# A change to a kernel

A Trainium2 kernel in raw Bass. Each change is traced through the code before it is run; then its result is given, and at the end why.

## The inputs

From the reference program:

~~~python
kernel_name = 'mk_gnn_preln_d4_gnn_r16_1c521f'
~~~

The reference program's inputs, by name, type and shape:

~~~text
x: float32 [3125, 256]
src: int32 [103125]
dst: int32 [103125]
edge_attr_18: float32 [103125, 18]
edge_attr_64: float32 [103125, 64]
edge_type_8: int32 [103125]
edge_weight: float32 [103125]
L0_gnn_Wqkv: float32 [256, 512]
L0_gnn_bqkv: float32 [512]
L0_gnn_Wk_rpe: float32 [18, 128]
L0_gnn_bk_rpe: float32 [128]
L0_gnn_Wq_rpe: float32 [18, 128]
L0_gnn_bq_rpe: float32 [128]
L1_gnn_Wq: float32 [256, 256]
L1_gnn_bq: float32 [256]
L1_gnn_Wk: float32 [256, 256]
L1_gnn_bk: float32 [256]
L1_gnn_Wv: float32 [256, 256]
L1_gnn_bv: float32 [256]
L1_gnn_We: float32 [64, 32]
L1_gnn_be: float32 [32]
L1_gnn_Wo: float32 [256, 256]
L1_gnn_bo: float32 [256]
L1_gnn_ln1_g: float32 [256]
L1_gnn_ln1_b: float32 [256]
L1_gnn_ln2_g: float32 [256]
L1_gnn_ln2_b: float32 [256]
L1_gnn_W1: float32 [256, 1024]
L1_gnn_b1: float32 [1024]
L1_gnn_W2: float32 [1024, 256]
L1_gnn_b2: float32 [256]
L1_gnn_alpha: float32 [1]
L1_gnn_beta: float32 [1]
L2_gnn_weight: float32 [8, 256, 256]
L2_gnn_gamma: float32 [256]
L2_gnn_beta: float32 [256]
L3_gnn_W: float32 [256, 256]
L3_gnn_attn_l: float32 [4, 64]
L3_gnn_attn_r: float32 [4, 64]
L3_gnn_bias: float32 [256]
~~~

## The kernel

This version passes the check below. Parts that the changes do not touch are left out, as marked.

~~~python
from contextlib import ExitStack, contextmanager
import concourse.bass as bass
from concourse import mybir
F32 = mybir.dt.float32
BF16 = mybir.dt.bfloat16
I32 = mybir.dt.int32
ALU = mybir.AluOpType
ACT = mybir.ActivationFunctionType
AX_X = mybir.AxisListType.X
P = 128
N, DIM, E = 3125, 256, 103125
BN = P - 2
NB = -(-N // BN)
# ... lines 14 to 27 left out
TB = -(-T // P)
# ... lines 29 to 32 left out
BIG = 1e30
DEN_EPS = 1e-16
GROUP = 5
MOST_HEADS = 16
GROUPS = NB // GROUP
# ... lines 38 to 55 left out
            def sbuf(name, shape, dt=F32):
                return ctx.enter_context(nc.sbuf_tensor(f"{label}_{name}", shape, dt))
            @staticmethod
            def sem(name):
                s = nc.alloc_semaphore(f"{label}_{name}")
                sems.append(s)
                return s
# ... lines 63 to 68 left out
def bc(ap, n):
    return ap.unsqueeze(len(ap.shape)).to_broadcast([*ap.shape, n])
# ... lines 71 to 81 left out
                def link(ins):
                    n[0] += 1
                    ins.then_inc(pool_step, 1)
                    pool.wait_ge(pool_step, n[0])
# ... lines 86 to 119 left out
    ps = C.psum
# ... lines 121 to 125 left out
    H = projected.shape[1]
    FA = A["edge_attr_64"].shape[1]
    HALF = G // 2
    KV = kv0.shape[1]
# ... lines 130 to 152 left out
        weight = ph.sbuf("weight", [P, TI])
# ... lines 154 to 200 left out
        shift = ph.sbuf("shift", [P, 1])
# ... lines 202 to 213 left out
        weights_in = ph.sem("weights_in")
        dve_step = ph.sem("dve_step")
        made = [0]
        def link(dve, ins):
            made[0] += 1
            ins.then_inc(dve_step, 1)
            dve.wait_ge(dve_step, made[0])
# ... lines 221 to 236 left out
            def _(act):
                fill_blank(act, by_src)
# ... lines 239 to 312 left out
            def _(pool):
                pool.memset(x[96:P], 0.0).then_inc(x_cleared, 1)
                pool.wait_ge(x_cleared, 1)
                pool.memset(x[:, NB - 1, :], 0.0).then_inc(x_cleared, 1)
# ... lines 317 to 344 left out
            def _(sp):
                full = (NB - 1) * BN
                sp.wait_ge(x_cleared, 2)
                sp.dma_start(x[0:BN, 0:NB - 1, :], A["x"][0:full].rearrange("(b p) w -> p b w", p=BN)).then_inc(x_in, 16)
                sp.dma_start(x[0:LAST, NB - 1, :], A["x"][full:N]).then_inc(x_in, 16)
                sp.dma_start(qkv_w[:], A["L0_gnn_Wqkv"].rearrange("(k p) n -> p k n", p=P)).then_inc(weights_in, 16)
                sp.dma_start(qkv_b[:], A["L0_gnn_bqkv"].rearrange("(o n) -> o n", o=1).to_broadcast([P, QW + KV])).then_inc(weights_in, 16)
# ... lines 352 to 568 left out
            def vector(dve, j, b, tail):
                u = b % 2
                if not opening(j, b, 2):
                    dve.wait_ge(next_used, at(j, b)(1, 0) - 1)
                position_ones(dve, keys_of[1], next_hi[:, u], next_lo[:, u], bass.ds(at(j, b)(G, 0), G), next_ready)
# ... lines 574 to 654 left out
            def _(dve):
                lay_out(dve, by_dst, ps[0:NB, TABLE, P:2 * P], 1)
                dve.wait_ge(weights_in, 32)
                dve.wait_ge(x_in, 32)
                dve.tensor_scalar(qkv_b[:, 0:QW], qkv_b[:, 0:QW], QSCALE, None, ALU.mult)
            @block.tensor
            def _(pe):
                lay_out_sums(pe, 1)
# ... lines 663 to 665 left out
        shift_ready = ph.sem("shift_ready")
# ... lines 667 to 788 left out
            def _(pe):
                for i, K in enumerate(keys_of):
                    pe.wait_ge(cont_step, 2 * i + 2)
                    for k in range(TB):
                        last = pe.matmul(ps[:, 2 * i + k // 4, P * (k % 4):P * (k % 4) + P],
                                         K.order.cont_key[:, k:k + 1].to_broadcast([P, P]), C.ident[:], start=True, stop=True)
                    last.then_inc(cont_rows, 1)
class Consts:
    pass
def make_constants(nc, ctx):
    def sb(name, shape, dt=F32):
        return ctx.enter_context(nc.sbuf_tensor(name, shape, dt))
    C = Consts()
    C.psum = ctx.enter_context(nc.psum_tensor("banks", [P, 8, 512], F32))
    C.ident, C.ident_b = sb("ident", [P, P]), sb("ident_b", [P, P], BF16)
    C.lower, C.upper = sb("lower", [P, P]), sb("upper", [P, P])
    C.ones, C.to_next = sb("ones", [P, P]), sb("to_next", [P, P])
    C.zeros_b = sb("zeros_b", [P, P], BF16)
    C.iota, C.iota_i, C.iota_b = sb("iota", [P, P]), sb("iota_i", [P, P], I32), sb("iota_b", [P, P], BF16)
    C.columns, C.minus_p = sb("columns", [P, 2, P]), sb("minus_p", [P, 1])
    C.far_blank = sb("far_blank", [P, DIM + 2 * MOST_HEADS])
    C.far_blanked = nc.alloc_semaphore("far_blanked")
    return C
def make_order(nc, ctx, label, attrs, width, **words):
    def sb(name, shape, dt=F32):
        return ctx.enter_context(nc.sbuf_tensor(f"{label}_{name}", shape, dt))
    O = Order(label, attrs, width, **words)
    O.rec = nc.dram_tensor(f"{label}_records", (EP, width), F32, kind="Internal").ap()
# ... lines 817 to 820 left out
    O.blanked = nc.alloc_semaphore(f"{label}_blanked")
# ... lines 822 to 825 left out
def edge_layer(nc, C, L, label, tab, q, acc, weights):
    kind, H, O, koff = L.kind, L.heads, L.order, L.koff
    MW, OW, ps = L.msg_width, L.out_width, C.psum
# ... lines 829 to 831 left out
    HG = G * H
    dh = DIM // H
    QW = L.q_width
# ... lines 835 to 887 left out
        run_max = ph.sbuf("run_max", [HG, P])
# ... lines 889 to 904 left out
        weights_in = ph.sem("weights_in")
# ... lines 906 to 1180 left out
                def exponentials(j, b):
                    act.wait_ge(below_done, at(j, b)(1, 1))
                    act.activation(expo[:], below[:], ACT.Exp).then_inc(exp_done, 1)
# ... lines 1184 to 1405 left out
def relation_sums(nc, C, O, label, tab, acc):
# ... lines 1407 to 1409 left out
    ps = C.psum
    BUFS = BUFS2
# ... lines 1412 to 1434 left out
        rows = ph.sbuf("rows", [P, BUFS, G, DIM])
# ... lines 1436 to 1515 left out
class Parts:
    def __init__(self, ph, L, far_dram):
        H, OW = L.heads, L.out_width
        self.far_dram = far_dram
        self.conts = ph.sbuf("conts", [P, TB, OW])
        self.same = ph.sbuf("same", [P, TRI, P])
        self.sums = ph.sbuf("sums", [P, TB, OW])
        self.dump_i = ph.sbuf("dump_i", [P, TB], I32)
        self.dump = ph.sbuf("dump", [P, TB])
        self.at_last = ph.sbuf("at_last", [P, TB])
# ... lines 1526 to 1536 stand in the diff
        self.conts_in = ph.sem("conts_in")
        self.max_turned = ph.sem("max_turned")
        self.row_ready = ph.sem("row_ready")
        self.conts_scaled = ph.sem("conts_scaled")
# ... lines 1541 to 1543 left out
        self.conts_ready = ph.sem("conts_ready")
        self.node_step = ph.sem("node_step")
# ... lines 1546 to 1556 stand in the diff
        self.max_row = sbuf("max_row", [H, TB * P])
        self.run_max = sbuf("run_max", [H, TB * P])
        self.factor = sbuf("factor", [P, TB, H])
# ... lines 1560 to 1562 left out
def same_column(k, i):
# ... lines 1564 to 1571 stand in the diff
            last = pe.matmul(C.psum[:, FAR_BANKS[k % len(FAR_BANKS)], 0:L.msg_width], S.same[:, same_column(k, i), :],
                             S.conts[:, i, 0:L.msg_width], start=(i == 0), stop=(i == k))
        last.then_inc(S.conts_summed, 1)
def move_parts(act, C, L, S):
    for k in range(TB):
        act.wait_ge(S.conts_summed, k + 1)
        act.copy(S.sums[:, k, 0:L.msg_width], C.psum[:, FAR_BANKS[k % len(FAR_BANKS)], 0:L.msg_width]).then_inc(S.sums_ready, 1)
def store_parts(pool, C, S):
    pool.wait_ge(C.far_blanked, 16 * len(C.far_tables))
    pool.wait_ge(S.node_step, 3)
    for k in range(TB):
        pool.wait_ge(S.sums_ready, k + 1)
        pool.indirect_dma_start(S.far_dram, bass.IndirectOffsetOnAxis(ap=S.row_i[:, k:k + 1], axis=0), S.sums[:, k, :], None
                                ).then_inc(S.far_out, 16)
def load_parts(sp, S):
    sp.wait_ge(S.far_out, 16 * TB)
# ... lines 1588 to 1594 stand in the diff
                             ).then_inc(S.node_step, 1)
    dve.wait_ge(S.node_step, 1)
    dve.scalar_tensor_tensor(out=S.spare[:], in0=S.of_node[:], scalar=0.0, in1=S.dump[:], op0=ALU.is_equal, op1=ALU.mult
                             ).then_inc(S.node_step, 1)
    dve.wait_ge(S.node_step, 2)
    dve.scalar_tensor_tensor(out=S.row_i[:], in0=S.of_node[:], scalar=-1.0, in1=S.spare[:], op0=ALU.add, op1=ALU.add
                             ).then_inc(S.node_step, 1)
def members(g):
# ... lines 1603 to 1637 stand in the diff
    own, far = home[:, group_of(g), :], S.far[:, group_of(g), :]
    heads = lambda t: t[:, :, 0:DIM].rearrange("p b (h d) -> p b h d", h=H)
    dve.wait_ge(S.conts_scaled, 1 + 2 * g + 2)
    dve.tensor_tensor(heads(own), heads(own), bc(S.dens[:, 0], dh), ALU.mult).then_inc(done, 1)
    dve.tensor_tensor(heads(far), heads(far), bc(S.dens[:, 1], dh), ALU.mult).then_inc(done, 1)
# ... lines 1643 to 1649 stand in the diff
        pass
    @staticmethod
    def gpsimd(pool):
# ... lines 1653 to 1658 stand in the diff
        pass
def split_parts(nc, C, L, ph, S, beside=Alone):
    H, O, MW, OW, ps = L.heads, L.order, L.msg_width, L.out_width, C.psum
    dh = DIM // H
    with ph.block() as block:
        @block.gpsimd
        def _(pool):
            pool.memset(S.conts[:, TB - 1, :], 0.0).then_inc(S.cleared, 1)
# ... lines 1667 to 1675 stand in the diff
            sp.wait_ge(S.cleared, 1)
            sp.dma_start(S.conts[:, 0:TB - 1, 0:OW],
# ... lines 1678 to 1683 stand in the diff
            for k in range(TB):
                last = pe.transpose(ps[0:H, k // 4, P * (k % 4):P * (k % 4) + P], S.conts[:, k, MW:MW + H], C.ident[:])
            last.then_inc(S.max_turned, 1)
            pe.wait_ge(S.row_ready, 1)
# ... lines 1688 to 1698 stand in the diff
            def link(ins):
# ... lines 1700 to 1726 stand in the diff
            link(dve.tensor_tensor(node, node, O.cont_all[:], ALU.mult))
# ... lines 1728 to 1733 stand in the diff
        self.stats = ph.sbuf(f"{name}_stats", [P, NB, 6])
        self.moments = ph.sbuf(f"{name}_moments", [P, NB, 2])
        self.root = ph.sbuf(f"{name}_root", [P, 3, NB])
        self.shift = ph.sbuf(f"{name}_shift", [P, NB])
        self.measured = ph.sem(f"{name}_measured")
        self.root_done = ph.sem(f"{name}_root_done")
        self.shift_ready = ph.sem(f"{name}_shift_ready")
# ... lines 1741 to 1746 left out
        last = dve.bn_aggr(out=M.moments[:, b, :], in_=M.stats[:, b, :])
# ... lines 1748 to 1759 left out
def join_and_project(nc, C, L, label, far_dram, home, x, tables, x_kept, h_kept, ln, weights, key_bias, q_scale, heads):
    ps, O = C.psum, L.order
    KV = 2 * DIM
    TURNED = 2
    KV_BANK, Q_BANK = (4, 6), (5, 7)
    with phase(nc, label) as ph:
        S = Parts(ph, L, far_dram)
# ... lines 1767 to 1770 left out
        weight = ph.sbuf("weight", [P, 2, KV + DIM])
# ... lines 1772 to 1782 stand in the diff
        h_ready = ph.sem("h_ready")
        h_stored = ph.sem("h_stored")
        hn_ready = ph.sem("hn_ready")
        turned = ph.sem("turned")
# ... lines 1787 to 1792 left out
        class Weights:
# ... lines 1794 to 1803 left out
            def tensor(pe):
                pe.wait_ge(vectors_in, 32)
                pe.wait_ge(weights_in, 112)
                for bank, cols in ((KV_BANK[0], slice(0, KV)), (Q_BANK[0], slice(KV, KV + DIM))):
                    for k in range(2):
                        last = pe.matmul(ps[:, bank, 0:cols.stop - cols.start], offset[:, k:k + 1].to_broadcast([P, P]), weight[:, k, cols],
                                         start=(k == 0), stop=(k == 1))
# ... lines 1811 to 1823 stand in the diff
                dve.tensor_tensor(bias[:, KV:KV + DIM], ps[:, Q_BANK[0], 0:DIM], bias[:, KV:KV + DIM], ALU.add).then_inc(bias_step, 1)
                dve.wait_ge(bias_step, 2)
                keys = bias[:, 0:DIM].rearrange("p (h d) -> p h d", h=heads)
                dve.tensor_tensor(keys, keys, key_more[:].unsqueeze(1).to_broadcast([P, heads, DIM // heads]), ALU.add).then_inc(bias_step, 1)
                dve.tensor_scalar(bias[:, KV:KV + DIM], bias[:, KV:KV + DIM], q_scale, None, ALU.mult).then_inc(bias_step, 1)
        S.split_tiles(L, ph.sbuf)
        split_parts(nc, C, L, ph, S, Weights)
# ... lines 1831 to 1837 stand in the diff
                    pool.wait_ge(h_ready, GROUP * g + GROUP)
                    pool.dma_start(h_kept[:, group_of(g), :], h[:, g % 2]).then_inc(h_stored, 16)
                pool.wait_ge(x_stored, 16 * GROUPS)
# ... lines 1841 to 1847 stand in the diff
                for u in range(3):
                    sp.wait_ge(stored[u], 16 * len(range(u, NB, 3)))
            @block.tensor
            def _(pe):
# ... lines 1852 to 1858 left out
                def multiply(b):
# ... lines 1860 to 1863 left out
                    for k in range(2):
                        pe.matmul(ps[:, KV_BANK[b % 2], :], hn_t[:, b % 2, k, :], weight[:, k, 0:KV], start=(k == 0), stop=(k == 1))
# ... lines 1866 to 1874 stand in the diff
                    for i in range(GROUP):
# ... lines 1876 to 1879 left out
            def _(act):
                def copy_turned(t, i):
# ... lines 1882 to 1884 left out
                    act.wait_ge(turned, b + 1)
# ... lines 1886 to 1897 stand in the diff
                    if inside:
                        roots(act, M1, g)
                    copy_turned(t, 3)
                    if inside:
                        act.wait_ge(M1.shift_ready, 2 * g + 2)
# ... lines 1903 to 1908 left out
                    if inside:
                        roots(act, M2, g)
                        act.wait_ge(M2.shift_ready, 2 * g + 2)
                        if g >= 2:
                            act.wait_ge(turned, GROUP * (g - 1))
                        for i, b in enumerate(members(g)):
                            act.activation(hn[:, g % 2, i, :], h[:, g % 2, i, :], ACT.Identity, bias=M2.shift[:, b:b + 1],
                                           scale=M2.root[:, 2, b:b + 1]).then_inc(hn_ready, 1)
# ... lines 1917 to 1923 stand in the diff
                    b = GROUP * (t - 1) + i
                    dve.wait_ge(mult_done, b + 1)
                    if b >= 3:
                        dve.wait_ge(stored[b % 3], 16 * (b // 3))
                    dve.tensor_tensor(stage[:, b % 3, :], ps[:, KV_BANK[b % 2], :], bias[:, 0:KV], ALU.add).then_inc(staged, 1)
                    dve.wait_ge(x_stored, 16 * (b // GROUP) + 16)
                    dve.tensor_tensor(x[:, b, :], ps[:, Q_BANK[b % 2], 0:DIM], bias[:, KV:KV + DIM], ALU.add).then_inc(q_kept, 1)
                for t in range(GROUPS + 1):
# ... lines 1932 to 1953 stand in the diff
                            dve.wait_ge(h_ready, b + 1)
                            measure(dve, M2, b, h[:, g % 2, i, :])
                        variances(dve, M2, g)
                    evacuate(t, 4)
                    if inside:
                        shifts(dve, M2, g)
# ... lines 1960 to 1963 left out
def join_and_forward(nc, C, L, label, far_dram, home, x, rel, x_kept, h_kept, out_w, out_b, alpha_dram, ln, w1, b1, w2, b2, beta_dram, rel_w):
    ps, O = C.psum, L.order
    FB = w1.shape[1] // P
# ... lines 1967 to 1971 left out
    RESULT = (4, 7)
    CHUNK_BANK = (7, 5, 6, 4)
    SLOTS = 6
    with phase(nc, label) as ph:
        S = Parts(ph, L, far_dram)
        M1, M2 = Norm(ph, "affine"), Norm(ph, "relu")
        weight_o, bias_o = ph.sbuf("weight_o", [P, 2, DIM]), ph.sbuf("bias_o", [P, DIM])
        weight1, bias1 = ph.sbuf("weight1", [P, 2, FB * P]), ph.sbuf("bias1", [P, FB])
        weight2, bias2 = ph.sbuf("weight2", [P, FB, DIM]), ph.sbuf("bias2", [P, DIM])
        weight_r = ph.sbuf("weight_r", [P, 2, R * DIM])
        alpha, beta = ph.sbuf("alpha", [P, 1]), ph.sbuf("beta", [P, 1])
        gain, offset = ph.sbuf("gain", [P, 2]), ph.sbuf("offset", [P, 2])
        y = ph.sbuf("y", [P, 2, GROUP, DIM])
        turned_t = ph.sbuf("turned_t", [P, 3, 2, P])
        vectors_in = ph.sem("vectors_in")
        weights_in = ph.sem("weights_in")
        relations_in = ph.sem("relations_in")
        offset_done = ph.sem("offset_done")
        weights_scaled = ph.sem("weights_scaled")
        bias_ready = ph.sem("bias_ready")
# ... lines 1992 to 1997 left out
        bias_added = ph.sem("bias_added")
# ... lines 1999 to 2012 left out
        class Weights(Alone):
            @staticmethod
            def sync(sp):
                with nc.allow_non_contiguous_dma(reason="vectors with an element per row of the weights"):
                    for tile, v in ((gain, ln[0]), (offset, ln[1])):
                        sp.dma_start(tile[:], v.rearrange("(k p) -> p k", p=P)).then_inc(vectors_in, 16)
                    sp.dma_start(bias1[:], b1.rearrange("(f p) -> p f", p=P)).then_inc(vectors_in, 16)
                for tile, v in ((alpha, alpha_dram), (beta, beta_dram)):
                    sp.dma_start(tile[:], v.rearrange("(o n) -> o n", o=1).to_broadcast([P, 1])).then_inc(vectors_in, 16)
                for tile, v in ((bias_o, out_b), (bias2, b2)):
                    sp.dma_start(tile[:], v.rearrange("(o n) -> o n", o=1).to_broadcast([P, DIM])).then_inc(vectors_in, 16)
                for tile, w in ((weight1, w1), (weight_o, out_w), (weight2, w2)):
# ... lines 2025 to 2030 stand in the diff
        yn = ph.sbuf("yn", [P, 3, DIM])
        h2 = ph.sbuf("h2", [P, 3, DIM])
        hidden = ph.sbuf("hidden", [P, 2, FB, P])
        stage = ph.sbuf("stage", [P, SLOTS, CHUNK])
        with ph.block() as block:
            @block.gpsimd
            def _(pool):
                def add_bias(g):
# ... lines 2039 to 2052 stand in the diff
                for k in range(2):
                    pool.tensor_scalar(weight1[:, k, :], weight1[:, k, :], gain[:, k:k + 1], None, ALU.mult).then_inc(weights_scaled, 1)
                pool.wait_ge(x_in, 16)
                for g in range(GROUPS):
                    pool.tensor_tensor(x[:, group_of(g), :], x[:, group_of(g), :], bias2[:].unsqueeze(1).to_broadcast([P, GROUP, DIM]), ALU.add
# ... lines 2058 to 2060 left out
                    pool.tensor_tensor(x[:, group_of(g), :], x[:, group_of(g), :], y[:, g % 2], ALU.add).then_inc(xy_ready, 1)
                    if g + 2 < GROUPS:
# ... lines 2063 to 2069 stand in the diff
                for g in range(GROUPS):
                    if g + 2 < GROUPS:
# ... lines 2072 to 2082 left out
            def _(pe):
# ... lines 2084 to 2132 left out
                def chunks(b, t):
                    pe.wait_ge(turned_copied, t + 1)
                    for c in range(CHUNKS):
                        if count["tables"]:
                            pe.wait_ge(staged, CHUNKS * (b - 1) + c + 1)
                        for k in range(2):
                            last = pe.matmul(ps[:, CHUNK_BANK[c], :], turned_t[:, t % 3, k, :], weight_r[:, k, CHUNK * c:CHUNK * c + CHUNK],
# ... lines 2140 to 2158 stand in the diff
                        banks_free()
                        for b in members(g):
# ... lines 2161 to 2186 left out
            def _(act):
# ... lines 2188 to 2195 left out
                def norm_y(b):
                    act.wait_ge(M1.shift_ready, 2 * (b // GROUP) + 2)
                    act.activation(yn[:, b % 3, :], y[:, b // GROUP % 2, b % GROUP, :], ACT.Identity, bias=M1.shift[:, b:b + 1],
                                   scale=M1.root[:, 2, b:b + 1]).then_inc(yn_ready, 1)
                def gelus(b):
                    if b >= 2:
                        act.wait_ge(forward_done, b - 1)
                    for f in range(FB):
                        if f % FH == 0:
                            act.wait_ge(hidden_mult, 2 * b + f // FH + 1)
                        act.activation(hidden[:, b % 2, f, :], ps[:, HIDDEN + f // FH, P * (f % FH):P * (f % FH) + P], ACT.Gelu,
                                       bias=bias1[:, f:f + 1]).then_inc(hidden_ready, 1)
# ... lines 2208 to 2211 left out
                def evacuate(b):
                    for c in range(CHUNKS):
                        n = CHUNKS * b + c
                        act.wait_ge(chunk_done, n + 1)
# ... lines 2216 to 2227 stand in the diff
                            norm_x(first - GROUP)
                            norm_x(first - GROUP + 1)
                        if g < 3:
                            roots(act, M1, g)
                    elif stage_name == "forward":
# ... lines 2233 to 2249 left out
                    elif stage_name == "tables":
                        copy_turned(chunk_done, CHUNKS * first + CHUNKS)
                        for b in members(g):
# ... lines 2253 to 2256 left out
                            evacuate(b)
                            if b == first and 3 <= g + 1 < GROUPS:
                                roots(act, M1, g + 1)
                            if b == first + 1 and g + 1 < GROUPS:
                                norm_y(GROUP * (g + 1))
# ... lines 2262 to 2277 stand in the diff
                            dve.tensor_tensor(y[:, g % 2, i, :], ps[:, RESULT[b % 2], 0:DIM], y[:, g % 2, i, :], ALU.add).then_inc(y_ready, 1)
                        for i, b in enumerate(members(g)):
# ... lines 2280 to 2292 left out
def batch_norm_and_tables(nc, C, label, agg, x, right, feat, gamma_dram, beta_dram, w_dram, att_l_dram, att_r_dram):
    ps = C.psum
    H = att_l_dram.shape[0]
    DH = DIM // H
    WIDE = DIM + 2 * H
# ... lines 2298 to 2306 left out
        weight = ph.sbuf("weight", [P, 2, WIDE])
# ... lines 2308 to 2312 left out
        shift = ph.sbuf("shift", [P, NB])
# ... lines 2314 to 2318 left out
        weights_in = ph.sem("weights_in")
# ... lines 2320 to 2335 left out
        shift_ready = ph.sem("shift_ready")
# ... lines 2337 to 2345 left out
            def _(pool):
                pool.memset(valid[:], 1.0).then_inc(valid_set, 1)
                pool.wait_ge(valid_set, 1)
                pool.affine_select(out=valid[:], in_=valid[:], compare_op=ALU.is_gt, fill=0.0, base=LAST,
                                   pattern=[[0, 1]], channel_multiplier=-1).then_inc(valid_set, 1)
                for b in range(NB):
                    pool.wait_ge(staged, b + 1)
                    pool.tensor_copy(right[:, b, :], stage[:, b % 3, H + DIM:WIDE]).then_inc(right_kept, 1)
# ... lines 2354 to 2418 left out
                def evacuate(b):
                    act.wait_ge(mult_done, b + 1)
                    if b >= 3:
                        act.wait_ge(stored[b % 3], 16 * (b // 3))
                        act.wait_ge(right_kept, b - 2)
                    act.copy(stage[:, b % 3, :], ps[:, PRODUCT + b % 4, 0:WIDE]).then_inc(staged, 1)
# ... lines 2425 to 2499 left out
def combine(nc, C, L, label, far_dram, home, target, bias_dram, out):
    O = L.order
    with phase(nc, label) as ph:
        S = Parts(ph, L, far_dram)
        bias = ph.sbuf("bias", [P, DIM])
        bias_in = ph.sem("bias_in")
        bias_added = ph.sem("bias_added")
        x_added = ph.sem("x_added")
        stored = ph.sem("stored")
        class Bias(Alone):
            @staticmethod
# ... lines 2511 to 2530 stand in the diff
                    sp.dma_start(out[b0 * BN:(b0 + blocks) * BN].rearrange("(b p) w -> p b w", p=BN), target[0:BN, b0:b0 + blocks, :]
# ... lines 2532 to 2551 stand in the diff
                    dve.tensor_tensor(rows, rows, home[:, group_of(g), 0:DIM], ALU.add).then_inc(x_added, 1)
def build(nc, A, out):
    with ExitStack() as ctx:
        C = make_constants(nc, ctx)
        by_src = make_order(nc, ctx, "by_src", 18, 24, one=18, seg=19, lo=20, idx=21)
        by_dst = make_order(nc, ctx, "by_dst", 32, 40, seg=32, lo=33, idx=34, rel=35, weight=36)
        C.orders = (by_src, by_dst)
        x = ctx.enter_context(nc.sbuf_tensor("x", [P, NB, DIM], F32))
        def table(name, rows, cols):
            return nc.dram_tensor(name, (rows, cols), F32, kind="Internal").ap()
        build_constants(nc, C)
        C.ends = table("ends", TB * P, DIM + 2 * MOST_HEADS)
        C.far_tables = [(heads, table(f"far{i}", FAR_ROWS + TB * P, DIM + 2 * heads))
                        for i, heads in enumerate((16, 8, A["L3_gnn_attn_l"].shape[0]))]
# ... lines 2566 to 2568 left out
        L = Layer(0, H0, by_src, P, P)
        with nc.sbuf_tensor("acc0", [P, NB, L.out_width], F32) as acc:
# ... lines 2571 to 2576 left out
            x_kept, h_kept = (nc.dram_tensor(name, (P, NB, DIM), F32, kind="Internal").ap() for name in ("x1_kept", "h1_kept"))
            join_and_project(nc, C, L, "tables1", far0, acc, x, kv1, x_kept, h_kept, (A["L1_gnn_ln1_g"], A["L1_gnn_ln1_b"]),
                             [(A[f"L1_gnn_W{c}"], A[f"L1_gnn_b{c}"]) for c in "qkv"], A["L1_gnn_be"], (DIM // H1) ** -0.5, H1)
        L = Layer(1, H1, by_dst, DIM, DIM)
        with nc.sbuf_tensor("acc1", [P, NB, L.out_width], F32) as acc:
# ... lines 2582 to 2589 left out
        L = Layer(3, H3, by_dst, H3, H3)
        with nc.sbuf_tensor("right3", [P, NB, H3], F32) as right:
# ... lines 2592 to 2595 left out
            with nc.sbuf_tensor("acc3", [P, NB, L.out_width], F32) as acc:
# ... lines 2597 to 2619 left out
~~~

## The check

Each version is built for the chip and then run in the instruction-level simulator with its race detector on. The run must end, and the outputs must be finite and agree with the reference within bounds. A version can fail by a data race, a semaphore race, a deadlock, NaN or inf, wrong values, a read of memory that it has not written, or a refusal by the build. The simulator fills memory that was never written with NaN and refuses most reads of bytes that still belong to an earlier tile.

## Change 1, to the kernel above

~~~diff
--- before.py
+++ after.py
@@ -1526,11 +1526,10 @@
         self.of_node, self.spare = ph.sbuf("of_node", [P, TB]), ph.sbuf("spare", [P, TB])
         self.row_i = ph.sbuf("row_i", [P, TB], I32)
         self.far = ph.sbuf("far", [P, NB, OW])
-        self.shift = ph.sbuf("shift", [P, 2, GROUP, H])
-        self.most = ph.sbuf("most", [P, GROUP, H])
+        self.shift = ph.sbuf("shift", [P, 2, NB, H])
+        self.most = ph.sbuf("most", [P, NB, H])
         self.dens = ph.sbuf("dens", [P, 2, GROUP, H])
         self.inverse = ph.sbuf("inverse", [P, 2, GROUP, H])
-        self.scale = ph.sbuf("scale", [P, 2, GROUP, H])
         self.cleared = ph.sem("cleared")
         self.far_cleared = ph.sem("far_cleared")
         self.dump_ready = ph.sem("dump_ready")
@@ -1546,11 +1545,10 @@
         self.conts_summed = ph.sem("conts_summed")
         self.sums_ready = ph.sem("sums_ready")
         self.far_out = ph.sem("far_out")
-        self.far_in = [ph.sem(f"far_in{g}") for g in range(GROUPS)]
+        self.far_in = ph.sem("far_in")
         self.shift_ready = ph.sem("shift_ready")
         self.scale_ready = ph.sem("scale_ready")
         self.post_step = ph.sem("post_step")
-        self.joined = ph.sem("joined")
     def split_tiles(self, L, sbuf):
         H = L.heads
         self.cont_pen = sbuf("cont_pen", [H, TB * P + 1])
@@ -1564,8 +1562,8 @@
     return i * TB - i * (i - 1) // 2 + k - i
 def sum_parts(pe, C, L, S):
     pe.wait_ge(S.same_ready, TB)
-    pe.wait_ge(S.conts_ready, 2)
     for k in range(TB):
+        pe.wait_ge(S.conts_ready, k + 2)
         if k >= len(FAR_BANKS):
             pe.wait_ge(S.sums_ready, k + 1 - len(FAR_BANKS))
         for i in range(k + 1):
@@ -1588,7 +1586,7 @@
     sp.wait_ge(S.far_cleared, 1)
     for g in range(GROUPS):
         rows = S.far_dram[GROUP * g * BN:GROUP * (g + 1) * BN, :]
-        sp.dma_start(S.far[0:BN, group_of(g), :], rows.rearrange("(b p) w -> p b w", p=BN)).then_inc(S.far_in[g], 16)
+        sp.dma_start(S.far[0:BN, group_of(g), :], rows.rearrange("(b p) w -> p b w", p=BN)).then_inc(S.far_in, 16)
 def rows_of_parts(dve, S):
     dve.wait_ge(S.dump_ready, 2)
     dve.scalar_tensor_tensor(out=S.of_node[:], in0=S.at_last[:], scalar=BLANK_SEG, in1=S.at_last[:], op0=ALU.is_lt, op1=ALU.mult
@@ -1603,35 +1601,34 @@
     return range(GROUP * g, GROUP * g + GROUP)
 def group_of(g):
     return slice(GROUP * g, GROUP * g + GROUP)
-def group_exponentials(act, S, g):
-    act.wait_ge(S.shift_ready, 2 * g + 2)
-    if g:
-        act.wait_ge(S.joined, g)
-    act.activation(S.scale[:], S.shift[:], ACT.Exp).then_inc(S.scale_ready, 1)
-def group_maxima(dve, L, S, home, g):
+def exponentials(act, S):
+    act.wait_ge(S.shift_ready, 2)
+    act.activation(S.shift[:], S.shift[:], ACT.Exp).then_inc(S.scale_ready, 1)
+def maxima(dve, L, S, home):
     H, MW = L.heads, L.msg_width
-    own, far = home[:, group_of(g), :], S.far[:, group_of(g), :]
-    dve.wait_ge(S.far_in[g], 16)
-    dve.tensor_tensor(S.most[:], far[:, :, MW:MW + H], own[:, :, MW:MW + H], ALU.max).then_inc(S.post_step, 1)
-    dve.wait_ge(S.post_step, 5 * g + 1)
-    dve.tensor_tensor(S.shift[:, 0], own[:, :, MW:MW + H], S.most[:], ALU.subtract).then_inc(S.shift_ready, 1)
-    dve.tensor_tensor(S.shift[:, 1], far[:, :, MW:MW + H], S.most[:], ALU.subtract).then_inc(S.shift_ready, 1)
+    own, far = home[:, :, MW:MW + H], S.far[:, :, MW:MW + H]
+    dve.wait_ge(S.far_in, 16 * GROUPS)
+    dve.tensor_tensor(S.most[:], far, own, ALU.max).then_inc(S.post_step, 1)
+    dve.wait_ge(S.post_step, 1)
+    dve.tensor_tensor(S.shift[:, 0], own, S.most[:], ALU.subtract).then_inc(S.shift_ready, 1)
+    dve.tensor_tensor(S.shift[:, 1], far, S.most[:], ALU.subtract).then_inc(S.shift_ready, 1)
 def group_scales(dve, L, S, home, has_edges, g):
     H, MW = L.heads, L.msg_width
     own, far = home[:, group_of(g), :], S.far[:, group_of(g), :]
-    made = [5 * g + 1]
+    scale, most = S.shift[:, :, group_of(g), :], S.most[:, group_of(g), :]
+    made = [4 * g + 1]
     def link(ins):
         made[0] += 1
         ins.then_inc(S.post_step, 1)
         dve.wait_ge(S.post_step, made[0])
-    dve.wait_ge(S.scale_ready, g + 1)
-    dve.tensor_tensor(S.dens[:, 0], own[:, :, DIM:MW], S.scale[:, 0], ALU.mult)
-    link(dve.tensor_tensor(S.dens[:, 1], far[:, :, DIM:MW], S.scale[:, 1], ALU.mult))
-    link(dve.scalar_tensor_tensor(out=S.most[:], in0=S.dens[:, 0], scalar=DEN_EPS, in1=S.dens[:, 1], op0=ALU.add, op1=ALU.add))
-    link(dve.reciprocal(S.inverse[:, 0], S.most[:]))
+    dve.wait_ge(S.scale_ready, 1)
+    dve.tensor_tensor(S.dens[:, 0], own[:, :, DIM:MW], scale[:, 0], ALU.mult)
+    link(dve.tensor_tensor(S.dens[:, 1], far[:, :, DIM:MW], scale[:, 1], ALU.mult))
+    link(dve.scalar_tensor_tensor(out=most, in0=S.dens[:, 0], scalar=DEN_EPS, in1=S.dens[:, 1], op0=ALU.add, op1=ALU.add))
+    link(dve.reciprocal(S.inverse[:, 0], most))
     link(dve.tensor_tensor(S.inverse[:, 1], S.inverse[:, 0], bc(has_edges[:, group_of(g)], H), ALU.mult))
-    dve.tensor_tensor(S.dens[:, 0], S.scale[:, 0], S.inverse[:, 1], ALU.mult).then_inc(S.conts_scaled, 1)
-    dve.tensor_tensor(S.dens[:, 1], S.scale[:, 1], S.inverse[:, 1], ALU.mult).then_inc(S.conts_scaled, 1)
+    dve.tensor_tensor(S.dens[:, 0], scale[:, 0], S.inverse[:, 1], ALU.mult).then_inc(S.conts_scaled, 1)
+    dve.tensor_tensor(S.dens[:, 1], scale[:, 1], S.inverse[:, 1], ALU.mult).then_inc(S.conts_scaled, 1)
 def group_join(dve, L, S, home, g, done, extra=0):
     H = L.heads
     dh = DIM // H
@@ -1643,7 +1640,6 @@
     dve.wait_ge(done, (3 + extra) * g + 2)
     dve.tensor_tensor(own[:, :, 0:DIM], own[:, :, 0:DIM], far[:, :, 0:DIM], ALU.add).then_inc(done, 1)
     dve.wait_ge(done, (3 + extra) * g + 3)
-    dve.sem_inc(S.joined, 1)
 class Alone:
     @staticmethod
     def sync(sp):
@@ -1653,6 +1649,9 @@
         pass
     @staticmethod
     def tensor(pe):
+        pass
+    @staticmethod
+    def scalar(act):
         pass
     @staticmethod
     def vector(dve):
@@ -1667,9 +1666,7 @@
             pool.iota(S.dump_i[:], pattern=[[P, TB]], base=FAR_ROWS + 1, channel_multiplier=1).then_inc(S.dump_ready, 1)
             pool.wait_ge(S.dump_ready, 1)
             pool.tensor_copy(S.dump[:], S.dump_i[:]).then_inc(S.dump_ready, 1)
-            pool.wait_ge(S.dump_ready, 2)
-            pool.memset(S.far[96:P], 0.0).then_inc(S.far_cleared, 1)
-            pool.wait_ge(S.far_cleared, 1)
+            store_parts(pool, C, S)
             beside.gpsimd(pool)
         @block.sync
         def _(sp):
@@ -1678,6 +1675,7 @@
                          C.ends[0:(TB - 1) * P, 0:OW].rearrange("(b p) w -> p b w", p=P)).then_inc(S.conts_in, 16)
             sp.dma_start(S.conts[0:TLAST, TB - 1, 0:OW], C.ends[(TB - 1) * P:T, 0:OW]).then_inc(S.conts_in, 16)
             beside.sync(sp)
+            load_parts(sp, S)
         @block.tensor
         def _(pe):
             pe.wait_ge(S.conts_in, 32)
@@ -1688,11 +1686,16 @@
             for k in range(TB):
                 last = pe.transpose(ps[:, 2, H * k:H * k + H], S.max_row[:, P * k:P * k + P], C.ident[0:H, 0:H])
             last.then_inc(S.max_turned, 1)
+            sum_parts(pe, C, L, S)
             beside.tensor(pe)
         @block.scalar
         def _(act):
+            act.copy(S.far[96:P].rearrange("p b w -> p (b w)"), C.far_blank[96:P, 0:1].to_broadcast([P - 96, NB * OW])
+                     ).then_inc(S.far_cleared, 1)
             act.wait_ge(S.conts_scaled, 1)
             act.activation(S.factor[:], S.below[:], ACT.Exp).then_inc(S.factor_done, 1)
+            move_parts(act, C, L, S)
+            beside.scalar(act)
         @block.vector
         def _(dve):
             made = [0]
@@ -1700,27 +1703,28 @@
                 made[0] += 1
                 ins.then_inc(S.dve_step, 1)
                 dve.wait_ge(S.dve_step, made[0])
-            link(dve.memset(S.cont_pen[:], -BIG))
+            dve.memset(S.cont_pen[:, 0:1], -BIG)
+            dve.memset(S.cont_pen[:, TB * P:TB * P + 1], -BIG)
             link(dve.tensor_tensor(S.cont_pen[:, 1:TB * P], O.cont_all[0:H, 1:TB * P], O.cont_all[0:H, 0:TB * P - 1], ALU.not_equal))
             link(dve.tensor_scalar(S.cont_pen[:, 1:TB * P], S.cont_pen[:, 1:TB * P], -BIG, None, ALU.mult))
-            dve.wait_ge(S.max_turned, 1)
-            dve.tensor_copy(S.max_row[:, 0:512], ps[0:H, 0, :])
-            link(dve.tensor_copy(S.max_row[:, 512:TB * P], ps[0:H, 1, 0:TB * P - 512]))
-            link(dve.tensor_tensor_scan(S.run_max[:], S.cont_pen[:, 0:TB * P], S.max_row[:], -BIG, ALU.add, ALU.max))
-            dve.tensor_tensor_scan(S.max_row[:, ::-1], S.cont_pen[:, 1:TB * P + 1][:, ::-1], S.run_max[:, ::-1], -BIG,
-                                   ALU.add, ALU.max).then_inc(S.row_ready, 1)
             for i in range(TB):
                 first = same_column(i, i)
                 dve.tensor_scalar(S.same[:, first:first + TB - i, :].rearrange("p k e -> p (k e)"), O.cont_all[:, P * i:TB * P],
                                   O.cont_key[:, i:i + 1], None, ALU.is_equal).then_inc(S.same_ready, 1)
+            dve.wait_ge(S.max_turned, 1)
+            turned_max = ps[0:H, 0:2, :].rearrange("h b e -> h (b e)")[:, 0:TB * P]
+            link(dve.tensor_tensor_scan(S.run_max[:], S.cont_pen[:, 0:TB * P], turned_max, -BIG, ALU.add, ALU.max))
+            dve.tensor_tensor_scan(S.max_row[:, ::-1], S.cont_pen[:, 1:TB * P + 1][:, ::-1], S.run_max[:, ::-1], -BIG,
+                                   ALU.add, ALU.max).then_inc(S.row_ready, 1)
             dve.wait_ge(S.max_turned, 2)
             turned = ps[:, 2, 0:TB * H].rearrange("p (k h) -> p k h", k=TB)
             dve.tensor_tensor(S.below[:], S.conts[:, :, MW:MW + H], turned, ALU.subtract).then_inc(S.conts_scaled, 1)
             dve.tensor_copy(S.sums[:, :, MW:MW + H], turned)
             dve.wait_ge(S.factor_done, 1)
-            v = S.conts[:, :, 0:DIM].rearrange("p k (h d) -> p k h d", h=H)
-            dve.tensor_tensor(v, v, bc(S.factor[:], dh), ALU.mult).then_inc(S.conts_ready, 1)
             dve.tensor_tensor(S.conts[:, :, DIM:MW], S.conts[:, :, DIM:MW], S.factor[:], ALU.mult).then_inc(S.conts_ready, 1)
+            for k in range(TB):
+                v = S.conts[:, k, 0:DIM].rearrange("p (h d) -> p h d", h=H)
+                dve.tensor_tensor(v, v, bc(S.factor[:, k, :], dh), ALU.mult).then_inc(S.conts_ready, 1)
             node = S.node_row[:]
             dve.tensor_tensor(node[:, 0:TB * P - 1], O.cont_all[:, 0:TB * P - 1], O.cont_all[:, 1:TB * P], ALU.not_equal)
             link(dve.memset(node[:, TB * P - 1:TB * P], 1.0))
@@ -1728,6 +1732,7 @@
             by_tile = node.rearrange("p (k e) -> p k e", k=TB)
             link(dve.tensor_tensor(by_tile, by_tile, C.ident[:].unsqueeze(1).to_broadcast([P, TB, P]), ALU.mult))
             link(dve.tensor_reduce(S.at_last[:], by_tile, AX_X, ALU.add))
+            rows_of_parts(dve, S)
             beside.vector(dve)
 class Norm:
     def __init__(self, ph, name):
@@ -1772,11 +1777,13 @@
         bias = ph.sbuf("bias", [P, KV + DIM])
         key_more = ph.sbuf("key_more", [P, DIM // heads])
         gain, offset = ph.sbuf("gain", [P, 2]), ph.sbuf("offset", [P, 2])
+        gain_q = ph.sbuf("gain_q", [P, 2])
         stage = ph.sbuf("stage", [P, 3, KV])
         weights_in = ph.sem("weights_in")
         vectors_in = ph.sem("vectors_in")
         offset_done = ph.sem("offset_done")
         weights_scaled = ph.sem("weights_scaled")
+        gain_ready = ph.sem("gain_ready")
         bias_step = ph.sem("bias_step")
         x_added = ph.sem("x_added")
         x_stored = ph.sem("x_stored")
@@ -1811,13 +1818,19 @@
                 last.then_inc(offset_done, 1)
             @staticmethod
             def gpsimd(pool):
-                pool.wait_ge(offset_done, 1)
+                pass
+            @staticmethod
+            def scalar(act):
+                act.wait_ge(offset_done, 1)
+                act.wait_ge(gain_ready, 1)
                 for k in range(2):
-                    pool.tensor_scalar(weight[:, k, 0:KV], weight[:, k, 0:KV], gain[:, k:k + 1], None, ALU.mult).then_inc(weights_scaled, 1)
-                    pool.tensor_scalar(weight[:, k, KV:KV + DIM], weight[:, k, KV:KV + DIM], gain[:, k:k + 1], q_scale, ALU.mult, ALU.mult
+                    for cols, factor in ((slice(0, KV), gain), (slice(KV, KV + DIM), gain_q)):
+                        act.activation(weight[:, k, cols], weight[:, k, cols], ACT.Identity, bias=C.far_blank[:, 0:1], scale=factor[:, k:k + 1]
                                        ).then_inc(weights_scaled, 1)
             @staticmethod
             def vector(dve):
+                dve.wait_ge(vectors_in, 32)
+                dve.tensor_scalar(gain_q[:], gain[:], q_scale, None, ALU.mult).then_inc(gain_ready, 1)
                 dve.wait_ge(weights_in, 112)
                 dve.wait_ge(offset_done, 1)
                 dve.tensor_tensor(bias[:, 0:KV], ps[:, KV_BANK[0], :], bias[:, 0:KV], ALU.add).then_inc(bias_step, 1)
@@ -1831,7 +1844,6 @@
         with ph.block() as block:
             @block.gpsimd
             def _(pool):
-                store_parts(pool, C, S)
                 for g in range(GROUPS):
                     pool.wait_ge(x_added, 4 * g + 4)
                     pool.dma_start(x_kept[:, group_of(g), :], x[:, group_of(g), :]).then_inc(x_stored, 16)
@@ -1841,7 +1853,6 @@
                 pool.wait_ge(h_stored, 16 * GROUPS)
             @block.sync
             def _(sp):
-                load_parts(sp, S)
                 for b in range(NB):
                     sp.wait_ge(staged, b + 1)
                     sp.dma_start(tables[b * BN:b * BN + BN, :], stage[0:BN, b % 3, :]).then_inc(stored[b % 3], 16)
@@ -1866,9 +1877,9 @@
                     for k in range(2):
                         last = pe.matmul(ps[:, Q_BANK[b % 2], 0:DIM], hn_t[:, b % 2, k, :], weight[:, k, KV:KV + DIM], start=(k == 0), stop=(k == 1))
                     last.then_inc(mult_done, 1)
-                sum_parts(pe, C, L, S)
                 pe.wait_ge(weights_scaled, 4)
                 pe.wait_ge(S.sums_ready, TB)
+                pe.wait_ge(bias_step, 2)
                 for g in range(GROUPS):
                     b0 = GROUP * g
                     turn(b0)
@@ -1886,12 +1897,10 @@
                     if b >= 2:
                         act.wait_ge(mult_done, b - 1)
                     act.copy(hn_t[:, b % 2], ps[:, TURNED + b % 2, 0:2 * P].rearrange("p (k e) -> p k e", k=2)).then_inc(turned_copied, 1)
-                move_parts(act, C, L, S)
+                exponentials(act, S)
                 for t in range(GROUPS + 1):
                     g = t
                     inside = g < GROUPS
-                    if inside:
-                        group_exponentials(act, S, g)
                     copy_turned(t, 0)
                     copy_turned(t, 1)
                     copy_turned(t, 2)
@@ -1917,7 +1926,7 @@
             @block.vector
             def _(dve):
                 dve.wait_ge(bias_step, 4)
-                rows_of_parts(dve, S)
+                maxima(dve, L, S, home)
                 def evacuate(t, i):
                     if t < 1:
                         return
@@ -1932,22 +1941,20 @@
                     g = t
                     inside = g < GROUPS
                     if inside:
-                        group_maxima(dve, L, S, home, g)
                         group_scales(dve, L, S, home, O.has_edges, g)
-                    evacuate(t, 0)
-                    if inside:
                         group_join(dve, L, S, home, g, x_added, 1)
                         rows = x[:, group_of(g), :]
                         dve.tensor_tensor(rows, rows, home[:, group_of(g), 0:DIM], ALU.add).then_inc(x_added, 1)
-                    evacuate(t, 1)
+                    evacuate(t, 0)
                     if inside:
                         dve.wait_ge(x_added, 4 * g + 4)
                         for b in members(g):
                             measure(dve, M1, b, x[:, b, :])
                         variances(dve, M1, g)
-                    evacuate(t, 2)
+                    evacuate(t, 1)
                     if inside:
                         shifts(dve, M1, g)
+                    evacuate(t, 2)
                     evacuate(t, 3)
                     if inside:
                         for i, b in enumerate(members(g)):
@@ -2025,6 +2032,26 @@
                     sp.dma_start(tile[:], w.rearrange("(k p) n -> p k n", p=P)).then_inc(weights_in, 16)
                 load_h(sp, 0)
                 load_h(sp, 1)
+            @staticmethod
+            def gpsimd(pool):
+                pool.wait_ge(vectors_in, 112)
+                pool.wait_ge(weights_in, 48)
+                pool.tensor_scalar(weight_o[:], weight_o[:], alpha[:], None, ALU.mult).then_inc(weights_scaled, 1)
+                pool.tensor_scalar(bias_o[:], bias_o[:], alpha[:], None, ALU.mult).then_inc(weights_scaled, 1)
+                pool.tensor_scalar(bias2[:], bias2[:], beta[:], None, ALU.mult).then_inc(weights_scaled, 1)
+            @staticmethod
+            def tensor(pe):
+                pe.wait_ge(vectors_in, 112)
+                pe.wait_ge(weights_in, 48)
+                for f in range(FB):
+                    for k in range(2):
+                        last = pe.matmul(ps[:, RESULT[0], f:f + 1], weight1[:, k, f * P:f * P + P], offset[:, k:k + 1],
+                                         start=(k == 0), stop=(k == 1))
+                last.then_inc(offset_done, 1)
+            @staticmethod
+            def vector(dve):
+                dve.wait_ge(offset_done, 1)
+                dve.tensor_tensor(bias1[:], ps[:, RESULT[0], 0:FB], bias1[:], ALU.add).then_inc(bias_ready, 1)
         with ExitStack() as split:
             S.split_tiles(L, lambda name, shape: split.enter_context(nc.sbuf_tensor(f"{label}_{name}", shape, F32)))
             split_parts(nc, C, L, ph, S, Weights)
@@ -2039,14 +2066,8 @@
                     pool.wait_ge(h_in[g % 2], 16 * (g // 2) + 16)
                     pool.tensor_tensor(y[:, g % 2], y[:, g % 2], bias_o[:].unsqueeze(1).to_broadcast([P, GROUP, DIM]), ALU.add
                                        ).then_inc(bias_added, 1)
-                pool.wait_ge(vectors_in, 112)
-                pool.wait_ge(weights_in, 48)
-                pool.tensor_scalar(weight_o[:], weight_o[:], alpha[:], None, ALU.mult).then_inc(weights_scaled, 1)
-                pool.tensor_scalar(bias_o[:], bias_o[:], alpha[:], None, ALU.mult).then_inc(weights_scaled, 1)
-                pool.tensor_scalar(bias2[:], bias2[:], beta[:], None, ALU.mult).then_inc(weights_scaled, 1)
                 pool.wait_ge(weights_scaled, 3)
                 add_bias(0)
-                store_parts(pool, C, S)
                 add_bias(1)
                 pool.tensor_scalar(weight2[:], weight2[:], beta[:], None, ALU.mult).then_inc(weights_scaled, 1)
                 pool.wait_ge(offset_done, 1)
@@ -2063,7 +2084,6 @@
                         add_bias(g + 2)
             @block.sync
             def _(sp):
-                load_parts(sp, S)
                 sp.dma_start(x[:], x_kept).then_inc(x_in, 16)
                 for r in range(R):
                     sp.dma_start(weight_r[:, :, r * DIM:r * DIM + DIM], rel_w[r].rearrange("(k p) n -> p k n", p=P)).then_inc(relations_in, 16)
@@ -2140,19 +2160,11 @@
                                              start=(k == 0), stop=(k == 1))
                         last.then_inc(chunk_done, 1)
                     count["tables"] += 1
-                sum_parts(pe, C, L, S)
                 for stage_name, g in stages_of_forward():
                     first, last_block = GROUP * g, GROUP * g + GROUP - 1
                     if stage_name == "out":
                         if g == 0:
                             pe.wait_ge(S.sums_ready, TB)
-                            pe.wait_ge(vectors_in, 112)
-                            pe.wait_ge(weights_in, 48)
-                            for f in range(FB):
-                                for k in range(2):
-                                    last = pe.matmul(ps[:, RESULT[0], f:f + 1], weight1[:, k, f * P:f * P + P], offset[:, k:k + 1],
-                                                     start=(k == 0), stop=(k == 1))
-                            last.then_inc(offset_done, 1)
                             pe.wait_ge(bias_ready, 1)
                             pe.wait_ge(weights_scaled, 3)
                         t = turn_out(first)
@@ -2216,12 +2228,10 @@
                         if n >= SLOTS:
                             act.wait_ge(stored[n % SLOTS], 16 * (n // SLOTS))
                         act.copy(stage[:, n % SLOTS, :], ps[:, CHUNK_BANK[c], :]).then_inc(staged, 1)
-                move_parts(act, C, L, S)
+                exponentials(act, S)
                 for stage_name, g in stages_of_forward():
                     first, last_block = GROUP * g, GROUP * g + GROUP - 1
-                    if stage_name == "join":
-                        group_exponentials(act, S, g)
-                    elif stage_name == "out":
+                    if stage_name == "out":
                         for b in members(g):
                             copy_turned(out_done, b + 1)
                         if g:
@@ -2262,16 +2272,12 @@
                                 norm_y(GROUP * (g + 1) + 1)
             @block.vector
             def _(dve):
-                rows_of_parts(dve, S)
+                maxima(dve, L, S, home)
                 for stage_name, g in stages_of_forward():
                     if stage_name == "join":
-                        group_maxima(dve, L, S, home, g)
                         group_scales(dve, L, S, home, O.has_edges, g)
                         group_join(dve, L, S, home, g, joined_rows)
                     elif stage_name == "out":
-                        if g == 0:
-                            dve.wait_ge(offset_done, 1)
-                            dve.tensor_tensor(bias1[:], ps[:, RESULT[0], 0:FB], bias1[:], ALU.add).then_inc(bias_ready, 1)
                         dve.wait_ge(bias_added, g + 1)
                         for i, b in enumerate(members(g)):
                             dve.wait_ge(out_done, b + 1)
@@ -2511,20 +2517,16 @@
             def sync(sp):
                 sp.dma_start(bias[:], bias_dram.rearrange("(o n) -> o n", o=1).to_broadcast([P, DIM])).then_inc(bias_in, 16)
             @staticmethod
-            def gpsimd(pool):
-                pool.wait_ge(bias_in, 16)
+            def vector(dve):
+                dve.wait_ge(bias_in, 16)
                 for g in range(GROUPS):
                     group = target[:, group_of(g), :]
-                    pool.tensor_tensor(group, group, bias[:].unsqueeze(1).to_broadcast([P, GROUP, DIM]), ALU.add).then_inc(bias_added, 1)
+                    dve.tensor_tensor(group, group, bias[:].unsqueeze(1).to_broadcast([P, GROUP, DIM]), ALU.add).then_inc(bias_added, 1)
         S.split_tiles(L, ph.sbuf)
         split_parts(nc, C, L, ph, S, Bias)
         with ph.block() as block:
-            @block.gpsimd
-            def _(pool):
-                store_parts(pool, C, S)
             @block.sync
             def _(sp):
-                load_parts(sp, S)
                 for g in range(GROUPS):
                     b0, blocks = g * GROUP, GROUP - (g == GROUPS - 1)
                     sp.wait_ge(x_added, 4 * g + 4)
@@ -2532,20 +2534,14 @@
                                  ).then_inc(stored, 16)
                 sp.dma_start(out[(NB - 1) * BN:N], target[0:LAST, NB - 1, :]).then_inc(stored, 16)
                 sp.wait_ge(stored, 16 * (GROUPS + 1))
-            @block.tensor
-            def _(pe):
-                sum_parts(pe, C, L, S)
             @block.scalar
             def _(act):
-                move_parts(act, C, L, S)
-                for g in range(GROUPS):
-                    group_exponentials(act, S, g)
+                exponentials(act, S)
             @block.vector
             def _(dve):
-                rows_of_parts(dve, S)
+                maxima(dve, L, S, home)
                 dve.wait_ge(bias_added, GROUPS)
                 for g in range(GROUPS):
-                    group_maxima(dve, L, S, home, g)
                     group_scales(dve, L, S, home, O.has_edges, g)
                     group_join(dve, L, S, home, g, x_added, 1)
                     rows = target[:, group_of(g), :]
~~~

### Trace

1. Hunks in order.
 - `Parts`: `shift` and `most` grow from GROUP to NB, `scale` is dropped, `far_in` becomes one semaphore, `joined` goes.
 - `sum_parts`: waits `conts_ready` at k + 2. `load_parts`: increments the shared `far_in`.
 - `exponentials` and `maxima` run once over all groups; `group_scales` reads slices of them.
 - `Alone.scalar` is added. In `split_parts`, store, load, sum, move and row computation all enter the first block, the `far` clear moves to ScalarE, `cont_pen` is cleared at its ends only, and the scan reads PSUM banks 0 and 1.
 - `join_and_project`: `gain_q`, `gain_ready`, weight scaling on ScalarE, a wait on `bias_step`, evacuations reordered.
 - `join_and_forward`: the scaling of `weight_o`, `bias_o` and `bias2` and the offset matmul (bank 4) move into the split.
 - `combine`: the bias add moves to VectorE.

2. Space: at H = 16, `shift` goes from 640 to 3200 bytes, `most` from 320 to 1600, and `scale` returns 640. The net is +3200 bytes plus 8 for `gain_q`. The total cannot be formed from the printed lines.

3. `far_in` takes five DMAs of 16. Can a partial sum satisfy its wait? The only wait is `16 * GROUPS` = 80, the complete total, so no early engine completion of another DMA can stand in. This meets the Trainium skill's DMA page, where only the full count means that all data landed.

4. `conts_ready`: the `DIM:MW` multiply gives 1, the k = 0 messages give 2, k = 1 gives 3, the last gives TB + 1. PE waits 2, 3, ..., TB + 1 and reads `conts[:, 0..k]`. Every tile read is covered.

5. `post_step`: `maxima` brings it to 1. `group_scales` has four `link` calls; g = 0 counts 2 to 5, g = 1 starts with `made` = 5, and g = 4 starts at 17 and ends at 21. `4 * g + 1` agrees. `most` slices are overwritten only after `scale_ready`, which ScalarE raises after `shift_ready` 2, so both subtractions have finished with `most`. The in-place Exp is ordered the same way. With `joined` gone, does anything still need it? `shift` is not rewritten after the in-place Exp, and the next group writes `dens` only after `group_join` has waited on `done`.

6. `cont_pen`: columns 0 and TB*P come from memsets, columns 1 to TB*P - 1 from the `not_equal` op; the union is the whole row. The small memsets carry no increment, but later VectorE instructions on that FIFO queue are waited on, and the first scan comes after those waits. The scan takes `cont_pen` from SBUF and `turned_max` from PSUM. One PSUM input is legal under the PSUM page, and the flattened view joins two consecutive 512-word banks. `max_turned` 1 orders the transposes before it. `max_row` is now first written by the second scan, before `row_ready`, and PE waits for that.

7. The `far` clear: `far[96:P]` has 32 partitions starting at 96, copied from `far_blank[96:P, 0:1]`. Its value and that of the zero bias rest on `build_constants`, which is left out; as a blank message column it is consistent with zero. `far_cleared` gates the loads through `sp.wait_ge(S.far_cleared, 1)`, so the overlap at partitions 96 to 125 is ordered.

8. Does the split block form a cycle? Pool's `store_parts` waits for `node_step` 3 (VectorE, `rows_of_parts`) and `sums_ready`. ScalarE's moves wait for PE's sums, which wait for VectorE's `conts_ready`. VectorE waits for `factor_done`, which precedes the moves on ScalarE. Sync performs `beside.sync` before waiting on `far_out`. `beside.vector` in the project needs `offset_done` from PE after the sums; `gain_ready` is raised before that wait, and ScalarE waits for both only after its moves. No edge runs backwards. `row_i` and the maximum columns of `sums` precede `node_step` 3 on VectorE.

9. Weight scaling: ScalarE waits `offset_done`, so PE has read `weight`, and `gain_ready`, so `gain` and `gain_q` exist. Increments are 2 × 2 = 4, matching `weights_scaled` 4. Project `Weights` defines its own `scalar`; the forward and combine classes inherit `Alone.scalar`.

10. PSUM: `beside.tensor` now follows `sum_parts` and writes banks 4 and 5 (project) or 4 (forward), with waits on loaded inputs only, while ScalarE may still be moving the last sums. Is one of those banks in `FAR_BANKS`? The Trainium skill's PSUM page makes a simultaneous access to one bank and quadrant an error. The value of `FAR_BANKS` is left out. The old forward waited `sums_ready` before its bank 4 matmul, but the same wait also protected `turn_out`. The printed lines do not establish an overlap, so this stays the main exposure.

11. Project order: `shifts` now comes before `evacuate(t, 2)`. ScalarE reaches `roots` after `copy_turned(t, 2)`, which needs `mult_done` for block 0 and the turn of block 2. Product banks alternate by b % 2, so block 0 needs only the previous group's evacuations, all finished. `evacuate(t, 1)` needs the product of block 1, likewise free. `copy_turned(t, 3)` needs block 1's product. The printed waits leave no cycle; PE's inner loop is partly left out. `x_stored` for group t - 1 needs `x_added` 4t, reached in the preceding trip.

12. Forward: pool raises `weights_scaled` to 3 in the split, and `add_bias(0)` still waits for 3. `weight1` is scaled only after `offset_done`. `bias1` is updated once, and PE waits `bias_ready`. The freed split tiles are not targets of the new `load_parts` DMA, since `S.far`, `S.sums` and `S.row_i` come from `ph.sbuf`.

13. Combine: VectorE adds the bias after `bias_in` 16, raising `bias_added` to 5, and waits for 5 before adding to `target`. No other engine touches `target` until `x_added`.

14. Weighing: the counts, lifetimes and dependency chains close. The riskiest access is the early offset matmul into banks 4 and 5 beside ScalarE's moves, where the unseen `FAR_BANKS` decides. Among the new accesses that can be settled, the riskiest is the in-place Exp over all groups, closed by `dve.wait_ge(S.scale_ready, 1)`. The forecast is a pass, with a PSUM bank conflict as the leading alternative.

Verdict before the run: it passes the check (chance of passing: 64 in 100).

### Result

The version failed with a semaphore race.

~~~text
SemaphoreRace: Pool (I-16402) increments semaphore 135:tables1_x_stored from 16 to 32 and is not ordered after DVE (I-17000)'s wait for it >= 16, which can be met by Pool (I-16398) (incremented it to 16) and also by this update: on hardware the wait may pass after either.
~~~

## Trying a fix

The message sets Pool's raise of `x_stored` from 16 to 32, the store of group 1, against VectorE's wait for 16. That wait is in `evacuate`, for blocks of group 0 in trip t = 1. Formerly `evacuate(t, 0)` made it before `group_join`, so it preceded `x_added` = 8, for which Pool's second store waits. The change moved `evacuate(t, 0)` behind the join and the `rows` addition. `x_added` can now reach 8 first, leaving both stores in flight on one semaphore. Step 11 checked only for deadlock. A repair must order each store's increment after the previous store's. A wait on Pool before each later store does so for every group and keeps VectorE's new order. The other printed DMA counts in the change wait for full totals.

~~~diff
--- before.py
+++ after.py
@@ -1847,4 +1847,6 @@
                 for g in range(GROUPS):
                     pool.wait_ge(x_added, 4 * g + 4)
+                    if g:
+                        pool.wait_ge(x_stored, 16 * g)
                     pool.dma_start(x_kept[:, group_of(g), :], x[:, group_of(g), :]).then_inc(x_stored, 16)
                     pool.wait_ge(h_ready, GROUP * g + GROUP)
~~~

Store g is issued only after stores 0 to g - 1 have brought `x_stored` to 16 * g, so its increment follows those counted by VectorE's wait. The new wait depends only on stores already issued by Pool, so it closes no cycle and takes no space. The remaining risk is a fault hidden later, in `join_and_forward` or `combine`, or one resting on unseen lines such as the `h_stored` wait. A pass is more likely than not. Chance of passing: 82 in 100.

The patched version passed the check.

The run confirms that ordering Pool's stores of `x` one after another clears the reported race, and that no further fault shows in the check; the patched version was not run on a chip. This cures the fault, and gives up the overlap of consecutive stores of `x` that the change had opened; before the change VectorE's wait kept them apart too. The sentence "A repair must order each store's increment after the previous store's" is too strict: ordering it after VectorE's wait would also do. The cause's "wait for full totals" is false of `dve.wait_ge(stored[b % 3], 16 * (b // 3))`, which counts part; there the next store needs a later `staged`. It is also false of the forward's waits on `h_in[g % 2]` and `stored[n % SLOTS]`, which count part as well; the DMAs that raise those stand in left-out lines, so their order rests on the check.

## Why change 1 failed

The rule: an increment that a wait did not count is safe when it is ordered after the wait, or after the increments that the wait counted. Here it was ordered after neither. Before the change the first held: VectorE made its wait before the join that lets Pool issue the next store. The patch supplies the second.

The results on a chip could go wrong too (not run). The Trainium skill's DMA page says two in-flight DMAs sharing a semaphore can fill the count before the first lands. VectorE could then overwrite group 0 of `x` while its store still reads it.

The trace in hindsight. Step 11 stopped short: "`x_stored` for group t - 1 needs `x_added` 4t, reached in the preceding trip." That sentence is true, but it tests only whether the wait can be met, not whether another store could meet it. Step 3 had asked exactly that question of `far_in`, with the DMA rule, but step 11 did not repeat it for `x_stored`.

The printed diff showed it: `evacuate(t, 0)` moves below `group_join` and the `x_added` add, and Pool's loop holds only `x_added` and `h_ready` waits between two `x_stored` stores.

Step 14's "counts, lifetimes and dependency chains close" falls with it. The bank conflict raised in step 10, and named in step 14 as the leading alternative, was not reported. The patched version leaves those lines unchanged and passed the check; with `FAR_BANKS` left out, the printed lines do not settle the question for the chip.

To carry over. When a change moves a wait on a DMA semaphore below the instruction that releases the next DMA on that same semaphore, check whether the next DMA's increments can meet the wait. A wait for an intermediate count needs more than being reachable: each increment that it does not count is safe when it is ordered after the wait, or after the increments that it does count.
